# A change to a kernel

A Trainium2 kernel in raw Bass. Each change is traced through the code before it is run; then its result is given, and at the end why.

## The inputs

From the reference program:

~~~python
kernel_name = 'mk_seq_postln_d2_jaxref_r4_9a4b2d'
~~~

The reference program's inputs, by name, type and shape:

~~~text
L0_attn_x: float32 [2, 2048, 256]
L0_attn_rms1_w: float32 [256]
L0_attn_rms2_w: float32 [256]
L0_attn_in_proj_w: float32 [1024, 256]
L0_attn_conv_w: float32 [512, 4]
L0_attn_conv_b: float32 [512]
L0_attn_x_proj_w: float32 [48, 512]
L0_attn_dt_proj_w: float32 [512, 16]
L0_attn_dt_proj_b: float32 [512]
L0_attn_A_log: float32 [512, 16]
L0_attn_D_skip: float32 [512]
L0_attn_out_proj_w: float32 [256, 512]
L0_attn_fc1_w: float32 [512, 256]
L0_attn_fc1_b: float32 [512]
L0_attn_fc2_w: float32 [512, 512]
L0_attn_fc2_b: float32 [512]
L0_attn_fc3_w: float32 [256, 512]
L0_attn_fc3_b: float32 [256]
L0_ffn_Wr: float32 [256, 8]
L0_ffn_Wg: float32 [8, 256, 128]
L0_ffn_Wu: float32 [8, 256, 128]
L0_ffn_Wd: float32 [8, 128, 256]
L0_ffn_Sg: float32 [256, 256]
L0_ffn_Su: float32 [256, 256]
L0_ffn_Sd: float32 [256, 256]
L0_ffn_expert_bias: float32 [8]
L1_attn_Wq: float32 [256, 256]
L1_attn_Wk: float32 [256, 256]
L1_attn_Wv: float32 [256, 256]
L1_attn_Wo: float32 [256, 256]
L1_ffn_ln_g: float32 [256]
L1_ffn_ln_b: float32 [256]
L1_ffn_w_qkv_l: float32 [256, 1536]
L1_ffn_w_out_l: float32 [512, 256]
L1_ffn_null_q: float32 [256]
L1_ffn_rt_q: float32 [1, 256]
L1_ffn_rt_kv: float32 [1, 256]
L1_ffn_rms_g: float32 [256]
L1_ffn_w_q_h: float32 [256, 512]
L1_ffn_w_kv_h: float32 [256, 8, 128]
L1_ffn_null_kv: float32 [2, 8, 64]
L1_ffn_w_out_h: float32 [512, 256]
~~~

## The kernel

This version passes the check below. Parts that the changes do not touch are left out, as marked.

~~~python
import math
from contextlib import ExitStack
import concourse.bass as bass
from concourse import mybir
F32 = mybir.dt.float32
BF16 = mybir.dt.bfloat16
F32R = mybir.dt.float32r
I32 = mybir.dt.int32
U32 = mybir.dt.uint32
ALU = mybir.AluOpType
ACT = mybir.ActivationFunctionType
AXX = mybir.AxisListType.X
# ... lines 13 to 15 left out
BATCH, SEQ = 2, 2048
TOK = BATCH * SEQ
TILES = TOK // P
GT = 4
GN = GT * P
# ... lines 21 to 71 left out
def normalize(st, v, y, stat, mv, rstd, S, turn, i, X):
# ... lines 73 to 75 left out
    for j in range(GT):
        st.then(v.tensor_scalar(X[:, bass.ds(i * GT + j, 1), :].rearrange("p a d -> p (a d)"), y[:, j, :], mv[:, j, 0:1],
                                rstd[:, j:j + 1], ALU.subtract, ALU.mult))
    st.wait()
def load_rows(sp, x, X, groups):
    tiles = slice(groups.start * GT, groups.stop * GT)
# ... lines 82 to 119 left out
def mamba_phase(nc, X, K, I):
    with ExitStack() as ctx:
# ... lines 122 to 156 left out
        bank = [A.ps(f"bank{k}") for k in range(2)]
        S = {n: A.sem(n) for n in (
            "x_first", "x_rest", "w_in", "a_exp", "ln_one", "a_neg", "made", "diags", "front", "scan", "tail",
            "var1", "rstd1_done", "xs1_full", "turned1", "xT1_full", "halo", "u_proj", "u_out", "conv_done", "u_full", "dbc_done", "dbc_out",
            "bc_parts", "dt_raw", "ramp_out", "dt_abs", "ex_done", "w_done", "rest_done", "log_done",
            "dt_done", "wdt_done", "bc_ready", "b_spread", "c_spread", "decay_done", "c_copied", "drive_done", "scan_done", "read_done", "joined", "read_used",
            "gated", "mixed", "x1_full", "x1_added", "z_proj", "z_out", "var2", "rstd2_done", "xs2_full", "turned2", "xT2_full",
# ... lines 164 to 186 left out
        xg = lambda i, j: X[:, bass.ds(i * GT + j, 1), :].rearrange("p a d -> p (a d)")
# ... lines 188 to 198 left out
        def _(pool):
# ... lines 200 to 234 left out
            def adds(i):
                pool.wait_ge(S["x1_full"], 2 * (i + 1))
                xi = X[:, bass.ds(i * GT, GT), :]
# ... lines 238 to 419 left out
        def _(act):
# ... lines 421 to 427 left out
            def turned(name, gain, i):
                for hh in range(DH):
                    act.wait_ge(S["turned" + name], DH * i + hh + 1)
                    a.activation(xT[:, hh, :], bank[hh][:, :], ACT.Copy, scale=gain[:, hh:hh + 1]).then_inc(S[f"xT{name}_full"], 1)
            def projected(f):
                act.wait_ge(S["halo"], f + 1)
                for m in range(MB):
                    act.wait_ge(S["u_proj"], MB * f + m + 1)
                    a.activation(ubuf[:, m, CONV - 1:], bank[m % 2][:, :], ACT.Copy).then_inc(S["u_out"], 1)
# ... lines 437 to 458 left out
            def mixed(i, k):
                    act.wait_ge(S["mixed"], 2 * i + k + 1)
                    a.activation(xs[:, 2 * k:2 * k + 2, :], bank[k][:, :].rearrange("p (j d) -> p j d", d=D), ACT.Copy).then_inc(S["x1_full"], 1)
            def outputs(i, k):
                act.wait_ge(S["fc3"], 2 * i + 2 - k)
                a.activation(X[:, bass.ds(i * GT + 2 * k, 2), :], bank[k][:, :].rearrange("p (j d) -> p j d", d=D), ACT.Copy)\
                 .then_inc(S["y_out"], 1)
            def rows_out(f):
                act.wait_ge(S["dbc_done"], f + 1)
                a.activation(dbc, bank[0][0:48, :], ACT.Copy).then_inc(S["dbc_out"], 1)
# ... lines 469 to 478 left out
            def body(i, tail, front):
# ... lines 480 to 485 left out
                def copies(n):
# ... lines 487 to 489 left out
                    a.activation(cs[n % 2][:, :], spread_c[:, :], ACT.Copy).then_inc(S["c_copied"], 1)
# ... lines 491 to 550 left out
        def _(dve):
# ... lines 552 to 564 left out
            def carry(f):
                dve.wait_ge(S["conv_done"], MB * f)
                v.tensor_scalar(ubuf[:, :, 0:CONV - 1], ubuf[:, :, GN:GN + CONV - 1], goes_on[:, bass.ds(f, 1)], None,
# ... lines 568 to 615 left out
            def body(i, tail, front):
# ... lines 617 to 634 left out
                def keeps(n):
                    dve.wait_ge(S["scan_done"], NS * i + n + 1)
                    st.then(v.tensor_scalar(last[:, n, :], state[BUF[n]][:, :, GN - 1], goes_on[:, bass.ds(i + 1, 1)], None, ALU.mult))
# ... lines 638 to 706 left out
def moe_phase(nc, X, K, Wr, Wg, Wu, Wd, Sg, Su, Sd, expert_bias):
    with ExitStack() as ctx:
# ... lines 709 to 729 left out
        S = {n: A.sem(n) for n in sems}
# ... lines 731 to 755 left out
        def _(pool):
# ... lines 757 to 759 left out
            def fetch(i):
                nc.gpsimd.tensor_copy(xg[:, :, :], X[:, bass.ds(i * GT, GT), :]).then_inc(S["xg_full"], 1)
# ... lines 762 to 853 left out
        def _(act):
            def turned(i):
                for hh in range(DH):
                    act.wait_ge(S["turned"], DH * i + hh + 1)
                    nc.scalar.activation(xT[:, hh, :], gate[hh][:, :], ACT.Copy).then_inc(S["xT_full"], 1)
# ... lines 859 to 869 left out
            def rounded(i, n):
                act.wait_ge(S["h_high"], UNITS * i + n + 1)
                nc.scalar.activation(h2[0][:, order[n], :], raw[:, n % 2, :], ACT.Copy).then_inc(S["h_rounded"], 1)
            def x_rounded(i):
                for hh in range(DH):
                    act.wait_ge(S["x_high"], DH * i + hh + 1)
                    nc.scalar.activation(x2[0][:, hh, :], xraw[:, hh, :], ACT.Copy).then_inc(S["x_rounded"], 1)
            nc.scalar.preload_act_table_set("silu_and_others")
            def weights_rounded(ks):
                for k in ks:
                    act.wait_ge(S["w_high"], k + 1)
                    nc.scalar.activation(PIECES[k][1], raw[:, k % 2, :], ACT.Copy).then_inc(S["w_rounded"], 1)
# ... lines 882 to 893 left out
        def _(dve):
# ... lines 895 to 949 left out
            def writes(st, i):
                dve.wait_ge(S["rstd_done"], i + 1)
                for j in range(GT):
                    st.then(v.tensor_scalar(X[:, bass.ds(i * GT + j, 1), :].rearrange("p a d -> p (a d)"), y[:, j, :], mv[:, j, 0:1],
                                            rstd[:, j:j + 1], ALU.subtract, ALU.mult))
            def body(i, first_, last):
# ... lines 956 to 973 left out
                for b in range(2):
# ... lines 975 to 977 left out
                    v.tensor_tensor(out=y[:, 2 * b:2 * b + 2, :], in0=turn[b][:, :].rearrange("p (j d) -> p j d", d=D),
                                    in1=X[:, bass.ds(i * GT + 2 * b, 2), :], op=ALU.add).then_inc(S["y_done"], 1)
# ... lines 980 to 997 left out
HW = 512
HT = HW // P
CHUNKS = SEQ // P
KEYS = 2 * P
VT = CHUNKS + 1
def banded_phase(nc, X, K, tag, W, heads, scale, shift, valid, norm=None, add=None, out=None):
    twin = W["q"].shape[1] == HW // 2
# ... lines 1005 to 1008 left out
    KB, VW = (HT // 2, HW // 2) if twin else (HT, HW)
    block_of = lambda p, a: p // per * 2 + a
    key_block = lambda p, a: p // per if twin else block_of(p, a)
    base_of = lambda p: p % per * rows
    head = lambda p, a: 2 * p + a if twin else block_of(p, a) * per + p % per
    HR = P // 2
    high_at = lambda blk: blk % 2 * HR
    halo = P - shift
    with ExitStack() as ctx:
        A = Alloc(nc, ctx, tag)
        wq, wk, wv = A.sb("wq", [P, DH, VW]), A.sb("wk", [P, DH, VW]), A.sb("wv", [P, DH, VW])
        wo = A.sb("wo", [P, KB, D])
# ... lines 1021 to 1023 left out
        if twin:
            QT, QL, KT = A.sb("QT", [P, 2 * KB, SEQ]), A.sb("QL", [P, KB, SEQ]), A.sb("KT", [P, 2 * KB, P + SEQ], F32R)
            own2 = A.sb("own2", [P, P // width // 2])
            ql = [A.sb(f"ql{k}", [P, heads, P], F32R) for k in range(2)]
        else:
            QT, KT = A.sb("QT", [P, KB, SEQ]), A.sb("KT", [P, KB, P + SEQ])
# ... lines 1030 to 1034 left out
        qs = [A.sb(f"qs{k}", [P, heads, P], F32R if twin else F32) for k in range(2)]
# ... lines 1036 to 1038 left out
        raw, khigh = ([a[:, :, :].rearrange("p a j -> p (a j)") for a in some] for some in (prob, vs))
        probT = [A.sb(f"probT{k}", [P, 4, P]) for k in range(2)]
        nmax, sums, inv = ([A.sb(f"{n}{k}", [P, heads]) for k in range(2)] for n in ("nmax", "sums", "inv"))
        mixed, other = A.sb("mixed", [P, KB, P]), A.sb("other", [P, KB, P])
# ... lines 1043 to 1047 left out
        bank = [A.ps(f"bank{k}") for k in range(8)]
        score, turned, outT = bank[0:4], bank[4:6], bank[6:8]
        S = {n: A.sem(n) for n in (
            "w_in", "made", "xs_full", "turned", "xT_full", "proj", "proj_out", "v_done", "v_out", "halo", "var", "rstd_done",
            "q_copied", "v_copied", "masked", "scored", "maxed", "exped", "inverted", "scaled", "scaled2", "prob_turned", "probT_full", "outT_done",
            "mixed_full", "out_done", "y_done", "x_done", "picks", "picked0", "picked1",
            "var1", "rstd1_done", "last", "kept", "stored", "started", "groups", "q_high", "q_low", "k_high", "k_rounded", "k_low")}
# ... lines 1055 to 1061 left out
        VB = GN // VW
        VTILES = CHUNKS + (1 if halo else 0)
        VOUT = CHUNKS // VB + (1 if halo else 0)
        VGROUP = GT // VB
        BODIES = CHUNKS // 2
        AHEAD = 3 if twin else 2
        MIX, PROJECT, ADD, WRITE = (1, 3, 4, 6) if twin else (1, 2, 2, 3)
# ... lines 1069 to 1072 left out
        def _(sp):
# ... lines 1074 to 1077 left out
            if out is not None:
                rows_of = out.rearrange("b (t p) d -> p (b t) d", p=P)
                for g in range(GROUPS):
                    tiles = slice(g * GT, (g + 1) * GT)
# ... lines 1082 to 1085 left out
        def _(pool):
# ... lines 1087 to 1096 left out
            if twin:
# ... lines 1098 to 1101 left out
            made.chain(g.memset(edge[:, 0:shift], -BIG))
            if twin:
                made.chain(g.memset(raw[0], 0.0))
                made.chain(g.tensor_copy(KT[:, :, 0:shift], raw[0].rearrange("p (m j) -> p m j", j=shift)))
            else:
                made.chain(g.memset(KT[:, :, 0:shift], 0.0))
            if halo:
                made.chain(g.memset(edge[:, shift + SEQ:], -BIG))
                made.chain(g.memset(KT[:, :, shift + SEQ:], 0.0))
# ... lines 1111 to 1120 left out
            def prepare(b, cc, k, half=0):
# ... lines 1122 to 1125 left out
                if add:
                    g.tensor_copy(pick[k][:, :], add[1][:, bass.ds(c, 1)]).then_inc(S["picks"], 1)
                ins = alone_in(qs[k], QT[:, :, bass.ds(cc * P, P)], own2 if twin else own)
                if twin:
                    if isinstance(cc, int):
                        pool.wait_ge(S["q_low"], KB * SGROUPS * (b + 1))
                        pool.wait_ge(S["k_low"], KB * SGROUPS * (b + 1))
                        pool.wait_ge(S["k_rounded"], KB * SGROUPS * (b + 1))
                    ins = alone_in(ql[k], QL[:, :, bass.ds(cc * P, P)], own)
# ... lines 1135 to 1138 left out
                g.tensor_tensor(out=mask[k][:, :], in0=band[:, :], in1=edge[:, bass.ds(cc * P, KEYS)],
# ... lines 1140 to 1142 left out
                g.tensor_copy(vs[k][:, :, :], V[:, bass.ds(cc, 2), :]).then_inc(S["v_copied"], 1)
            def gather(k):
                if add:
                    g.indirect_dma_start(out=picked[k][:, :], out_offset=None, in_=add[0],
                                         in_offset=bass.IndirectOffsetOnAxis(ap=pick[k][:, 0:1], axis=0)).then_inc(S[f"picked{k}"], 16)
# ... lines 1148 to 1156 left out
            with pool.Fori(0, BATCH) as b:
# ... lines 1158 to 1161 left out
                else:
                    with pool.Fori(0, SGROUPS) as s:
                        i = b * SGROUPS + s
                        pool.wait_ge(S["turned"], DH * i)
                        g.tensor_copy(xs[:, :, :], X[:, bass.ds(i * GT, GT), :]).then_inc(S["xs_full"], 1)
                if twin:
                    pool.wait_ge(S["q_high"], KB * SGROUPS * (b + 1))
                else:
                    pool.wait_ge(S["proj_out"], 2 * KB * SGROUPS * (b + 1))
                pool.wait_ge(S["v_out"], VOUT * (b + 1))
# ... lines 1172 to 1180 left out
        def _(pe):
# ... lines 1182 to 1184 left out
            def values(n, nb, j, first):
                if j % VB == 0 and not first:
                    pe.wait_ge(S["v_out"], nb - 1)
                for hh in range(DH):
                    ins = t.matmul(bank[4 + j // VB % 2][:, j % VB * VW:(j % VB + 1) * VW], xT[:, hh, j * P:(j + 1) * P], wv[:, hh, :],
                                   start=(hh == 0), stop=(hh == DH - 1))
                if j % VB == VB - 1 or j == GT:
                    ins.then_inc(S["v_done"], 1)
            def scores(b, c, k, p, first=False):
                j = k * pairs + p
                n = b * CHUNKS + c
                pe.wait_ge(S["exped"], n * pairs + (0 if first else p - 3))
                if p == 0:
                    pe.wait_ge(S["q_copied"], n + 1)
                    pe.wait_ge(S["masked"], n + 1)
                t.matmul(score[j % 4][:, :], identb[:, :], mask[k][:, :].unsqueeze(1).to_broadcast([P, 2, KEYS]),
                         start=True, stop=False)
                for a in range(2):
                    out_ = score[j % 4][:, a * KEYS:(a + 1) * KEYS]
                    h = head(p, a)
                    if twin:
                        keys = KT[:, h * 2 // OWN, bass.ds(c * P, KEYS)]
                        t.matmul(out_, qs[k][:, h, :], keys, start=False, stop=False)
                        ins = t.matmul(out_, ql[k][:, h, :], keys, start=False, stop=(a == 1))
                    else:
                        ins = t.matmul(out_, qs[k][:, h, :], KT[:, key_block(p, a), bass.ds(c * P, KEYS)], start=False, stop=(a == 1))
                ins.then_inc(S["scored"], 1)
            def turns(b, c, k, p):
                j = k * pairs + p
                n = b * CHUNKS + c
                pe.wait_ge(S["scaled"], n * pairs + p + 1)
                if twin and shared(p):
                    pe.wait_ge(S["scaled2"], n * (pairs // SHARE) + p // SHARE + 1)
                if p >= 2 or k:
                    pe.wait_ge(S["probT_full"], n * pairs + p - 1)
                else:
                    pe.wait_ge(S["probT_full"], n * pairs)
                for kt in range(2):
                    for a in range(2):
                        ins = t.transpose(turned[j % 2][:, (2 * kt + a) * P:(2 * kt + a + 1) * P],
                                          prob[j % 4][:, a, kt * P:(kt + 1) * P], K["ident"][:, :])
                ins.then_inc(S["prob_turned"], 1)
            def mixes(b, c, k, p):
                j = k * pairs + p
                n = b * CHUNKS + c
                pe.wait_ge(S["probT_full"], n * pairs + p + 1)
                if p == 0:
                    pe.wait_ge(S["y_done"], n - 1) if k else pe.wait_ge(S["y_done"], b * CHUNKS + before(c))
                    pe.wait_ge(S["v_copied"], n + 1)
                base, m = base_of(p), block_of(p, 0)
                for a in range(1 if twin else 2):
                    for kt in range(2):
                        h = p if twin else head(p, a)
                        ins = t.matmul(outT[k][base:base + rows, (m + a) * P:(m + a + (2 if twin else 1)) * P], vs[k][:, kt, h * rows:(h + 1) * rows],
                                       probT[j % 2][:, 2 * kt:2 * kt + 2, :].rearrange("p a q -> p (a q)") if twin else probT[j % 2][:, 2 * kt + a, :],
                                       start=(kt == 0), stop=(kt == 1), tile_position=(0, base))
                ins.then_inc(S["outT_done"], 1)
            before = lambda c: c - 1 if not isinstance(c, int) or c else 0
            def project(n, k):
                pe.wait_ge(S["mixed_full"], n + 1)
                for m in range(KB):
                    ins = t.matmul(outT[k][:, 0:D], mixed[:, m, :], wo[:, m, :], start=(m == 0), stop=(m == KB - 1))
                ins.then_inc(S["out_done"], 1)
            def body(b, c2, first, last):
                for k in range(2):
                    c = c2 * 2 + k
                    n = b * CHUNKS + c
                    for p in range(pairs):
                        if p + AHEAD < pairs:
                            scores(b, c, k, p + AHEAD, first and not k and p + AHEAD < 4)
                        elif not (k and last):
                            scores(b, c + 1, 1 - k, p + AHEAD - pairs)
                        turns(b, c, k, p)
                        if p:
                            mixes(b, c, k, p - 1)
                        elif k or not first:
                            mixes(b, c - 1, 1 - k, pairs - 1)
                        if p == PROJECT and (k or not first):
                            project(n - 1, 1 - k)
            with pe.Fori(0, BATCH) as b:
                with pe.Fori(0, SGROUPS) as s:
                    i = b * SGROUPS + s
                    pe.wait_ge(S["xs_full"], i + 1)
                    for hh in range(DH):
                        for j in range(GT):
                            ins = t.transpose(bank[hh][:, j * P:(j + 1) * P], xs[:, j, hh * P:(hh + 1) * P], K["ident"][:, :])
                        ins.then_inc(S["turned"], 1)
                    pe.wait_ge(S["xT_full"], DH * (i + 1))
                    for j in range(GT):
                        values(0, b * VOUT + s * VGROUP + j // VB, j, j // VB < 2)
                    for m in range(2 * KB):
                        w = wq if m < KB else wk
                        pe.wait_ge(S["proj_out"], 2 * KB * i + max(m - 1, 0))
                        for hh in range(DH):
                            ins = t.matmul(bank[2 + m % 2][:, :], w[:, hh, (m % KB) * P:(m % KB + 1) * P], xT[:, hh, halo:halo + GN],
                                           start=(hh == 0), stop=(hh == DH - 1))
                        ins.then_inc(S["proj"], 1)
                if halo:
                    values(0, b * VOUT + CHUNKS // VB, GT, False)
                for p in range(AHEAD):
                    scores(b, 0, 0, p, True)
                body(b, 0, True, False)
                with pe.Fori(1, BODIES - 1) as c2:
                    body(b, c2, False, False)
                body(b, BODIES - 1, False, True)
                mixes(b, CHUNKS - 1, 1, pairs - 1)
                project(b * CHUNKS + CHUNKS - 1, 1)
        @block.scalar
        def _(act):
            a_ = nc.scalar
            act.wait_ge(S["w_in"], LOADED)
            act.wait_ge(S["made"], made_steps[0])
            def exps(n, k, p, first):
                j = k * pairs + p
                act.wait_ge(S["maxed"], n * pairs + p + 1)
                if j >= 4 or not first:
                    act.wait_ge(S["prob_turned"], n * pairs + p - 3)
                else:
                    act.wait_ge(S["prob_turned"], n * pairs)
                for a in range(2):
                    h = head(p, a)
                    ins = a_.activation(prob[j % 4][:, a, :], score[j % 4][:, a * KEYS:(a + 1) * KEYS], ACT.Exp,
                                        bias=nmax[k][:, h:h + 1], accum_out=sums[k][:, h:h + 1])
                ins.then_inc(S["exped"], 1)
            def scales(n, k, p):
                act.wait_ge(S["inverted"], n * pairs + p + 1)
                for a in range(1 if shared(p) else 2):
                    h = head(p, a)
                    now = prob[(k * pairs + p) % 4][:, a, :]
                    ins = a_.activation(now, now, ACT.Copy, scale=inv[k][:, h:h + 1])
                ins.then_inc(S["scaled"], 1)
            def body(b, c2, first, last):
                for k in range(2):
                    n = b * CHUNKS + c2 * 2 + k
                    for p in range(pairs):
                        exps(n, k, p, first)
                        if twin and p:
                            scales(n, k, p - 1)
                        elif twin and (k or not first):
                            scales(n - 1, 1 - k, pairs - 1)
            with act.Fori(0, BATCH) as b:
                with act.Fori(0, SGROUPS) as s:
                    i = b * SGROUPS + s
                    if halo:
                        act.wait_ge(S["halo"], i + b + 1)
                    for hh in range(DH):
                        act.wait_ge(S["turned"], DH * i + hh + 1)
                        dst = xT[:, hh, halo:halo + GN]
                        if norm:
                            ins = a_.activation(dst, bank[hh][:, :], ACT.Identity, scale=gain[:, hh:hh + 1], bias=bias[:, hh:hh + 1])
                        else:
                            ins = a_.activation(dst, bank[hh][:, :], ACT.Copy)
                        ins.then_inc(S["xT_full"], 1)
                    for m in range(2 * KB):
                        act.wait_ge(S["proj"], 2 * KB * i + m + 1)
                        if twin:
                            act.wait_ge(S["q_low" if m < KB else "k_low"], KB * i)
                            a_.activation(raw[m], bank[2 + m % 2][:, :], ACT.Copy).then_inc(S["proj_out"], 1)
                        elif m >= KB:
# ... lines 1344 to 1355 stand in the diff
                body(b, BODIES - 1, False, True)
                if twin:
                    scales(b * CHUNKS + CHUNKS - 1, 1, pairs - 1)
        @block.vector
        def _(dve):
            v = nc.vector
            dve.wait_ge(S["made"], made_steps[0])
            if twin:
                v.tensor_reduce(keep[:, :], own[:, :].rearrange("p (h a) -> p a h", a=2), AXX, ALU.max).then_inc(S["kept"], 1)
                dve.wait_ge(S["kept"], 1)
                v.tensor_scalar(keep[:, :], keep[:, :], 1 / scale, None, ALU.mult).then_inc(S["kept"], 1)
                dve.wait_ge(S["kept"], 2)
            both = lambda p: slice(head(p, 0), head(p, 1) + 1, head(p, 1) - head(p, 0))
            def maxes(n, k, p, first=False):
                j = k * pairs + p
                dve.wait_ge(S["scored"], n * pairs + p + 1)
                if p == 0:
                    dve.wait_ge(S["exped"], n * pairs if first else (n - 1) * pairs)
                hs = both(p)
                v.tensor_reduce(nmax[k][:, hs], score[j % 4][:, :].rearrange("p (a j) -> p a j", j=KEYS), AXX, ALU.max,
                                negate=True).then_inc(S["maxed"], 1)
            def copies(n, k, p, first):
                j = k * pairs + p
                dve.wait_ge(S["prob_turned"], n * pairs + p + 1)
                if p >= 2 or k:
                    dve.wait_ge(S["outT_done"], n * pairs + p - 1)
                else:
                    dve.wait_ge(S["outT_done"], n * pairs if first else n * pairs + p - 1)
                v.tensor_copy(probT[j % 2][:, :, :], turned[j % 2][:, :].rearrange("p (n q) -> p n q", q=P))\
                 .then_inc(S["probT_full"], 1)
            def invert(n, k, p):
                dve.wait_ge(S["exped"], n * pairs + p + 1)
                v.reciprocal(inv[k][:, both(p)], sums[k][:, both(p)]).then_inc(S["inverted"], 1)
                if twin and not shared(p):
                    return
                dve.wait_ge(S["inverted"], n * pairs + p + 1)
                for a in range(1 if twin else 0, 2):
                    h = head(p, a)
                    now = prob[(k * pairs + p) % 4][:, a, :]
                    ins = v.tensor_scalar(now, now, inv[k][:, h:h + 1], None, ALU.mult)
                ins.then_inc(S["scaled2" if twin else "scaled"], 1)
            def mix(n, k):
                dve.wait_ge(S["outT_done"], (n + 1) * pairs)
                blocks = outT[k][:, :].rearrange("p (m q) -> p m q", q=P)
                if not twin:
                    v.tensor_copy(mixed[:, :, :], blocks).then_inc(S["mixed_full"], 1)
                    return
                v.tensor_scalar(other[:, :, :], blocks[:, 1::2, :], keep[:, 1:2], None, ALU.mult).then_inc(S["last"], 1)
                dve.wait_ge(S["last"], n + 1)
                v.scalar_tensor_tensor(out=mixed[:, :, :], in0=blocks[:, 0::2, :], scalar=keep[:, 0:1], in1=other[:, :, :],
                                       op0=ALU.mult, op1=ALU.add).then_inc(S["mixed_full"], 1)
            ENDS = 4 if add else 3
            def adds(b, c, n, k):
                st = Steps(dve, S["started"], ENDS, n)
                xc = X[:, bass.ds(n, 1), :].rearrange("p a d -> p (a d)")
                dve.wait_ge(S["out_done"], n + 1)
                v.tensor_tensor(out=y[:, :], in0=outT[k][:, 0:D], in1=xc, op=ALU.add).then_inc(S["y_done"], 1)
                dve.wait_ge(S["y_done"], n + 1)
                if add:
                    dve.wait_ge(S[f"picked{k}"], 16 * (b * BODIES + pair_of(c) + 1))
                    st.chain(v.tensor_tensor(out=y[:, :], in0=y[:, :], in1=picked[k][:, :], op=ALU.add))
                statistics(st, v, lambda j: y[:, :], stat1, mv1, rstd1, 1)
                v.tensor_scalar(mv1[:, 0, 1:2], mv1[:, 0, 1:2], LN_EPS, None, ALU.add).then_inc(S["var1"], 1)
                st.close()
            def writes(n):
                xc = X[:, bass.ds(n, 1), :].rearrange("p a d -> p (a d)")
                dve.wait_ge(S["rstd1_done"], n + 1)
                v.tensor_scalar(xc, y[:, :], mv1[:, 0, 0:1], rstd1[:, 0:1], ALU.subtract, ALU.mult).then_inc(S["x_done"], 1)
            pair_of = lambda c: c[0] + c[1]
            def body(b, c2, first, last):
                for k in range(2):
                    n = b * CHUNKS + c2 * 2 + k
                    for p in range(pairs):
                        if p + AHEAD < pairs:
                            maxes(n, k, p + AHEAD)
                        elif not (k and last):
                            maxes(n + 1, 1 - k, p + AHEAD - pairs)
                        if p + 1 < pairs:
                            invert(n, k, p + 1)
                        elif not (k and last):
                            invert(n + 1, 1 - k, 0)
                        copies(n, k, p, first and not k)
                        if k or not first:
                            if p == MIX:
                                mix(n - 1, 1 - k)
                            if p == ADD:
                                adds(b, (c2, 0 if k else -1), n - 1, 1 - k)
                            if p == WRITE:
                                writes(n - 1)
            with dve.Fori(0, BATCH) as b:
                if halo:
                    v.memset(xT[:, :, 0:halo], 0.0).then_inc(S["halo"], 1)
                with dve.Fori(0, SGROUPS) as s:
                    i = b * SGROUPS + s
                    st = Steps(dve, S["groups"], (1 + 2 * GT) if norm else 0, i)
                    if norm:
                        dve.wait_ge(S["turned"], DH * i)
                        xj = lambda j: X[:, bass.ds(i * GT + j, 1), :].rearrange("p a d -> p (a d)")
                        statistics(st, v, xj, stat, mv, rstd, GT)
                        v.tensor_scalar(mv[:, :, 1], mv[:, :, 1], LN_EPS, None, ALU.add).then_inc(S["var"], 1)
                        dve.wait_ge(S["rstd_done"], i + 1)
                        for j in range(GT):
                            ins = v.tensor_scalar(xs[:, j, :], xj(j), mv[:, j, 0:1], rstd[:, j:j + 1], ALU.subtract, ALU.mult)
                        ins.then_inc(S["xs_full"], 1)
                    for j in range(VGROUP):
                        dve.wait_ge(S["v_done"], b * VOUT + s * VGROUP + j + 1)
                        v.tensor_copy(V[:, bass.ds(s * GT + j * VB + (0 if halo else 1), VB), :],
                                      bank[4 + j % 2][:, :].rearrange("p (n e) -> p n e", e=VW)).then_inc(S["v_out"], 1)
                    if twin:
                        for m in range(KB):
                            dve.wait_ge(S["proj_out"], 2 * KB * i + m + 1)
                            for blk in (2 * m, 2 * m + 1):
                                at = slice(high_at(blk), high_at(blk) + HR)
                                for to in (0, HR):
                                    ins = high(v, QT[to:to + HR, blk, bass.ds(s * GN, GN)], raw[m][at, :])
                            ins.then_inc(S["q_high"], 1)
                        dve.wait_ge(S["k_rounded"], KB * i)
# ... lines 1473 to 1478 stand in the diff
                                at = slice(high_at(blk), high_at(blk) + HR)
                                ins = low(v, QL[at, m, bass.ds(s * GN, GN)], raw[m][at, :], QT[at, blk, bass.ds(s * GN, GN)])
                            ins.then_inc(S["q_low"], 1)
                        for m in range(KB):
                            dve.wait_ge(S["k_high"], KB * i + m + 1)
                            for blk in (2 * m, 2 * m + 1):
                                at, to = (slice(r, r + HR) for r in (high_at(blk), HR - high_at(blk)))
                                ins = low(v, KT[to, blk, bass.ds(s * GN + shift, GN)], raw[KB + m][at, :], khigh[m][at, :])
                            ins.then_inc(S["k_low"], 1)
                    if halo:
                        v.tensor_copy(xT[:, :, 0:halo], xT[:, :, GN:GN + halo]).then_inc(S["halo"], 1)
                    st.close()
                if halo:
                    dve.wait_ge(S["v_done"], VOUT * (b + 1))
                    v.tensor_copy(V[:, CHUNKS, :], bank[4 + GT // VB % 2][:, :]).then_inc(S["v_out"], 1)
                for p in range(AHEAD):
                    maxes(b * CHUNKS, 0, p, True)
                invert(b * CHUNKS, 0, 0)
                body(b, 0, True, False)
                with dve.Fori(1, BODIES - 1) as c2:
                    body(b, c2, False, False)
                body(b, BODIES - 1, False, True)
                n = b * CHUNKS + CHUNKS - 1
                mix(n, 1)
                adds(b, (BODIES - 1, 0), n, 1)
                writes(n)
def sliding_phase(nc, X, K, I):
    def valid(g, made, band):
        made.chain(g.affine_select(out=band[:, :], in_=band[:, :], compare_op=ALU.is_ge, fill=-BIG, base=-1,
                                   pattern=[[1, KEYS]], channel_multiplier=-1))
        made.chain(g.affine_select(out=band[:, :], in_=band[:, :], compare_op=ALU.is_ge, fill=-BIG, base=P,
                                   pattern=[[-1, KEYS]], channel_multiplier=1))
    W = {n: I["L1_attn_W" + n] for n in "qkvo"}
    banded_phase(nc, X, K, "sw", W, heads=16, scale=0.25, shift=P, valid=valid)
LH, DHD = 8, 64
NQ, NKV = 256, 512
QT_, KVT = NQ // P, NKV // P
K_EFF = [min(n * 9 / 8, SEQ) for n in (NQ, NKV)]
ITERS = 50
UNROLL = 7
DT = 8
BT = SEQ // P
PROBLEMS = 2 * BATCH
ROUTES = ((0, QT_), (1, QT_), (2, KVT), (3, KVT))
RANKED = BATCH * (QT_ + KVT)
SLOT = lambda q, blk: q % BATCH * (QT_ + KVT) + (QT_ if q >= BATCH else 0) + blk
KEY_SCALE, KEY_LOW = 2.0 ** -38, 2.0 ** -63
KEY_HIGH = 2.0 ** -31 * (1 - 2.0 ** -24)
HOT, ROWS = 4, 8
DIGITS = 14
def route_block(nc, X, K, I, R):
    T = BT
    with ExitStack() as ctx:
        A = Alloc(nc, ctx, "ro")
        rt = A.sb("rt", [P, 2, D])
        prod = [A.sb(f"prod{k}", [P, DT, D]) for k in range(3)]
        s, d, ex = A.sb("s", [P, PROBLEMS, T]), A.sb("d", [P, PROBLEMS, T]), A.sb("ex", [P, PROBLEMS, T])
        part, na, m, mk, lnt = (A.sb(n, [P, PROBLEMS]) for n in ("part", "na", "m", "mk", "lnt"))
        top, diag = A.sb("top", [PROBLEMS, 1]), A.sb("diag", [PROBLEMS, PROBLEMS])
        logk, first = A.sb("logk", [P, PROBLEMS]), A.sb("first", [P, PROBLEMS])
        ones, before = A.sb("ones", [P, P]), A.sb("before", [P, P])
        kneg = A.sb("kneg", [P, PROBLEMS, 4])
        base = A.sb("base", [P, PROBLEMS, T])
        go_on = A.sb("go_on", [P, PROBLEMS, T])
        iota, ptok = A.sb("iota", [P, NKV]), A.sb("ptok", [P, 1])
        score, key = A.sb("score", [P, PROBLEMS, T]), A.sb("key", [P, PROBLEMS, T])
        digit = A.sb("digit", [P, 4], U32)
        cand, kept, cut = A.sb("cand", [P, PROBLEMS, 4]), A.sb("kept", [P, PROBLEMS, 4]), A.sb("cut", [P, PROBLEMS])
        less = A.sb("less", [P, PROBLEMS * 4, T])
        lt, eq, sel, incl, rank = (A.sb(n, [P, PROBLEMS, T]) for n in ("lt", "eq", "sel", "incl", "rank"))
        count = A.sb("count", [P, PROBLEMS * 4])
        vals = A.sb("vals", [P, PROBLEMS, T, 5], BF16)
        zeros = A.sb("zeros", [P, P], BF16)
        hot = [A.sb(f"hot{k}", [P, NKV], BF16) for k in range(HOT)]
        rows = A.sb("rows", [P, RANKED], U32)
        small, totals, tri, tot = (A.ps(n) for n in ("small", "totals", "tri", "tot"))
        acc = [A.ps(f"acc{k}") for k in range(KVT)]
        lists = (acc[0:QT_], acc[QT_:2 * QT_], (totals, tri, tot, small), acc)
        H = R["heavy"]
        loads = heavy_loads(I, H)
        S = {n: A.sem(n) for n in ("loaded", "zeroed", "heavy_in", "weighed", "summed_up", "spilled", "made", "dve", "maxed", "max_turned", "max_diag", "max_spread", "shifted", "exped",
                                   "summed", "totalled", "logged", "low", "scored", "counted", "tallied", "flagged", "placed", "ties",
                                   "chosen", "vals_full", "hot_full", "hot_used", "listed", "rows_full", "gathered")}
# ... lines 1562 to 1578 left out
        def _(pool):
# ... lines 1580 to 1594 left out
            for r in range(2):
                half = slice(r * BATCH, (r + 1) * BATCH)
# ... lines 1597 to 1613 left out
            for q, blocks in ROUTES:
                for blk in range(blocks):
                    n = SLOT(q, blk)
                    pool.wait_ge(S["rows_full"], q + 1)
                    g.indirect_dma_start(out=R["x"][:, n, :], out_offset=None, in_=xd,
                                         in_offset=bass.IndirectOffsetOnAxis(ap=rows[:, n:n + 1], axis=0)).then_inc(S["gathered"], 16)
            pool.wait_ge(S["gathered"], 16 * RANKED)
        @block.tensor
        def _(pe):
# ... lines 1623 to 1646 left out
            for q, blocks in ROUTES:
                if q == PROBLEMS - 1:
                    pe.wait_ge(S["rows_full"], 2)
                for blk in range(blocks):
                    t.matmul(lists[q][blk][:, 0:5], zeros[:, :], vals[:, q, 0, :], start=True, stop=False)
# ... lines 1652 to 1654 left out
                with pe.Fori(0, T // ROWS) as t8:
                    for t_ in range(ROWS):
                        k = t_ % HOT
                        pe.wait_ge(S["hot_full"], q * T + t8 * ROWS + t_ + 1)
                        for blk in range(blocks):
                            ins = t.matmul(lists[q][blk][:, 0:5], hot[k][:, blk * P:(blk + 1) * P],
                                           vals[:, q, bass.ds(t8 * ROWS + t_, 1), :].rearrange("p a c -> p (a c)"), start=False, stop=False)
                        ins.then_inc(S["hot_used"], 1)
                for blk in range(blocks):
                    ins = t.matmul(lists[q][blk][:, 0:5], zeros[:, :], vals[:, q, 0, :], start=False, stop=True)
                ins.then_inc(S["listed"], 1)
        @block.scalar
        def _(act):
            a_ = nc.scalar
            a_.preload_act_table_set("natural_log_exp_and_others")
            tiles = s[:, :, :].rearrange("p (r b) t -> p r (b t)", r=2)
            with act.Fori(0, TILES // DT // 2) as i2:
                for k in range(2):
                    i = i2 * 2 + k
                    act.wait_ge(S["weighed"], i + 1)
                    for j in range(DT):
                        ins = a_.activation(prod[1 + k][:, j, :], prod[1 + k][:, j, :], ACT.Copy, accum_out=tiles[:, 1, bass.ds(i * DT + j, 1)])
                    ins.then_inc(S["summed_up"], 1)
            with act.Fori(0, (ITERS - 1) // UNROLL) as i7:
                for u in range(UNROLL):
                    i = i7 * UNROLL + u
                    act.wait_ge(S["shifted"], i + 1)
                    a_.activation(ex[:, :, :], d[:, :, :], ACT.Exp).then_inc(S["exped"], 1)
                    act.wait_ge(S["totalled"], i + 1)
                    a_.activation(lnt[:, :], totals[:, 0:PROBLEMS], ACT.Ln).then_inc(S["logged"], 1)
            act.wait_ge(S["low"], 1)
            a_.activation(score[:, :, :], d[:, :, :], ACT.Exp).then_inc(S["scored"], 1)
        @block.vector
        def _(dve):
# ... lines 1689 to 1694 left out
            with dve.Fori(0, TILES // DT) as i:
                st = Steps(dve, S["dve"], 2, i)
                xg = X[:, bass.ds(i * DT, DT), :]
                st.chain(tt(out=prod[0][:, :, :], in0=xg, in1=each(rt[:, 0, :], DT), op=ALU.mult))
                st.chain(v.tensor_reduce(tiles[:, 0, bass.ds(i * DT, DT)], prod[0][:, :, :], AXX, ALU.add))
# ... lines 1700 to 1779 left out
            nq = slice(0, BATCH)
# ... lines 1781 to 1785 left out
            def listed(q, blocks):
                dve.wait_ge(S["listed"], q + 1)
                for blk in range(blocks):
                    n = SLOT(q, blk)
                    st.then(v.tensor_reduce(R["score"][:, n:n + 1], lists[q][blk][:, 0:3], AXX, ALU.add))
                    with nc.allow_low_precision(reason="whole numbers"):
                        ins = v.tensor_reduce(rows[:, n:n + 1], lists[q][blk][:, 3:5], AXX, ALU.add)
                ins.then_inc(S["rows_full"], 1)
            for q, blocks in ROUTES:
                with dve.Fori(0, T // ROWS) as t8:
                    for t_ in range(ROWS):
# ... lines 1797 to 1799 left out
                        v.tensor_scalar(hot[k][:, 0:blocks * P], iota[:, 0:blocks * P], rank[:, q, bass.ds(t8 * ROWS + t_, 1)], None,
# ... lines 1801 to 1816 left out
def heavy_block(nc, X, K, I, R):
    RT = QT_ + KVT
    with ExitStack() as ctx:
# ... lines 1820 to 1833 left out
        bank = [A.ps(f"bank{k}") for k in range(8)]
        score, turned, outT, nullT, small = bank[0:3], bank[3:5], bank[5], bank[6], bank[7]
        S = {n: A.sem(n) for n in (
            "made", "dve", "var", "rstd_done", "xs_full", "turned", "xT_full", "q_done", "q_out", "k_done", "k_out", "v_done",
            "v_out", "null_scored", "null_out", "scored", "maxed", "exped", "prob_turned", "probT_full", "outT_done", "null_shift",
# ... lines 1839 to 1843 left out
        def _(sp):
            with sp.Fori(0, BATCH) as b:
                for k in range(QT_):
                    sp.wait_ge(S["y_full"], b * QT_ + k + 1)
                    sp.dma_start(R["out"][bass.ds(b * NQ + k * P, P), :], y[k][:, :]).then_inc(S["stored"], 16)
# ... lines 1849 to 1865 left out
        def _(pe):
            t = nc.tensor
            pe.wait_ge(S["made"], made_steps[0])
            with pe.Fori(0, BATCH) as b:
# ... lines 1870 to 1889 left out
                for j in range(KVT):
                    if j >= 2:
                        pe.wait_ge(S["v_out"], KVT * b + j - 1)
# ... lines 1893 to 1897 left out
                pe.wait_ge(S["v_out"], KVT * (b + 1))
                for k in range(QT_):
                    c = b * QT_ + k
                    tokens = slice(k * P, (k + 1) * P)
                    def scores(h, ahead=0):
                        tokens = slice((k + ahead) * P, (k + ahead + 1) * P)
# ... lines 1904 to 1957 left out
        def _(act):
            a_ = nc.scalar
            with act.Fori(0, BATCH) as b:
                for hh in range(DH):
                    act.wait_ge(S["turned"], DH * b + hh + 1)
                    a_.activation(kvT[:, hh, :], bank[hh][:, :], ACT.Copy, scale=gain[:, hh:hh + 1]).then_inc(S["xT_full"], 1)
                for hh in range(DH):
                    a_.activation(qT[:, hh, :], bank[2][:, hh * NQ:(hh + 1) * NQ], ACT.Copy, scale=gain[:, hh:hh + 1]).then_inc(S["xT_full"], 1)
                for n in range(2):
                    act.wait_ge(S["q_done"], 2 * b + n + 1)
                    a_.activation(Q[:, 2 * n:2 * n + 2, :], bank[3 + n][:, :].rearrange("p (m q) -> p m q", m=2), ACT.Copy,
                                  scale=DHD ** -0.5).then_inc(S["q_out"], 1)
                for m in range(HT):
                    act.wait_ge(S["k_done"], HT * b + m + 1)
                    a_.activation(KK[:, m, :], bank[5 + m % 2][:, :], ACT.Copy).then_inc(S["k_out"], 1)
                for k in range(QT_):
                    c = b * QT_ + k
                    for h in range(LH):
# ... lines 1976 to 1978 left out
                        a_.activation(prob[h % 3][:, :], score[h % 3][:, :], ACT.Exp, bias=nmax[:, h:h + 1],
                                      accum_out=sums[:, h:h + 1]).then_inc(S["exped"], 1)
                    act.wait_ge(S["null_shift"], c + 1)
                    a_.activation(nprob[:, :], nprob[:, :], ACT.Exp).then_inc(S["null_exped"], 1)
                    act.wait_ge(S["inv_turned"], c + 1)
                    a_.activation(nprobT[:, :], small[0:LH, 0:P], ACT.Copy).then_inc(S["nprobT_full"], 1)
                    a_.activation(invT[:, :], small[0:LH, P:2 * P], ACT.Copy).then_inc(S["invT_full"], 1)
                    act.wait_ge(S["spread"], c + 1)
                    a_.activation(invs[:, :, :], small[:, :].rearrange("p (m q) -> p m q", q=P), ACT.Copy).then_inc(S["invs_full"], 1)
        @block.vector
        def _(dve):
            v = nc.vector
            with dve.Fori(0, BATCH) as b:
                st = Steps(dve, S["dve"], 2 * RT + 3 + QT_ * (LH + 2), b)
                row = lambda j: R["x"][:, bass.ds(b * RT + j, 1), :].rearrange("p a d -> p (a d)")
# ... lines 1994 to 2001 left out
                for j in range(KVT):
                    dve.wait_ge(S["v_done"], KVT * b + j + 1)
                    v.tensor_scalar(V[:, j, :], bank[j % 2][:, :], R["score"][:, bass.ds(b * RT + QT_ + j, 1)], None,
                                    ALU.mult).then_inc(S["v_out"], 1)
                for k in range(QT_):
# ... lines 2007 to 2041 left out
                    v.tensor_scalar(y[k][:, :], small[:, 0:D], R["score"][:, bass.ds(b * RT + k, 1)], None, ALU.mult).then_inc(S["y_full"], 1)
                st.close()
def routed_phase(nc, X, K, I, out):
# ... lines 2045 to 2049 left out
    with ExitStack() as ctx:
        R = {"xd": nc.dram_tensor("x_rows", (TOK, D), F32).ap(), "out": nc.dram_tensor("heavy_rows", (BATCH * NQ + 1, D), F32).ap(),
             "pick": ctx.enter_context(nc.sbuf_tensor("pick", [P, TILES], U32))}
# ... lines 2053 to 2061 left out
        W = {"q": qkv[:, 0:HW], "k": qkv[:, HW:2 * HW], "v": qkv[:, 2 * HW:], "o": w("w_out_l")}
        banded_phase(nc, X, K, "li", W, heads=LH, scale=DHD ** -0.5, shift=P // 2, valid=valid, norm=(w("ln_g"), w("ln_b")),
# ... lines 2064 to 2096 left out
~~~

## The check

Each version is built for the chip and then run in the instruction-level simulator with its race detector on. The run must end, and the outputs must be finite and agree with the reference within bounds. A version can fail by a data race, a semaphore race, a deadlock, NaN or inf, wrong values, a read of memory that it has not written, or a refusal by the build. The simulator fills memory that was never written with NaN and refuses most reads of bytes that still belong to an earlier tile.

## Change 1, to the kernel above

~~~diff
--- before.py
+++ after.py
@@ -1344,12 +1344,6 @@
                             a_.activation(KT[:, m - KB, bass.ds(s * GN + shift, GN)], bank[2 + m % 2][:, :], ACT.Copy).then_inc(S["proj_out"], 1)
                         else:
                             a_.activation(QT[:, m, bass.ds(s * GN, GN)], bank[2 + m % 2][:, :], ACT.Copy).then_inc(S["proj_out"], 1)
-                    for m in range(KB if twin else 0):
-                        act.wait_ge(S["k_high"], KB * i + m + 1)
-                        for blk in (2 * m, 2 * m + 1):
-                            at = slice(high_at(blk), high_at(blk) + HR)
-                            ins = a_.activation(KT[at, blk, bass.ds(s * GN + shift, GN)], khigh[m][at, :], ACT.Copy)
-                        ins.then_inc(S["k_rounded"], 1)
                 body(b, 0, True, False)
                 with act.Fori(1, BODIES - 1) as c2:
                     body(b, c2, False, False)
@@ -1473,6 +1467,12 @@
                         for m in range(KB):
                             dve.wait_ge(S["proj_out"], 2 * KB * i + KB + m + 1)
                             high(v, khigh[m], raw[KB + m]).then_inc(S["k_high"], 1)
+                        for m in range(KB):
+                            dve.wait_ge(S["k_high"], KB * i + m + 1)
+                            for blk in (2 * m, 2 * m + 1):
+                                at = slice(high_at(blk), high_at(blk) + HR)
+                                ins = v.tensor_copy(KT[at, blk, bass.ds(s * GN + shift, GN)], khigh[m][at, :])
+                            ins.then_inc(S["k_rounded"], 1)
                         for m in range(KB):
                             dve.wait_ge(S["q_high"], KB * i + m + 1)
                             for blk in (2 * m, 2 * m + 1):
~~~

### Trace

1. Hunk 1 (scalar engine): removes, after the projection copies of each group, a loop over `m` in `KB`. It waited on `k_high`, copied `khigh[m][at, :]` into `KT[at, blk, ...]` with ACT Copy, and incremented `k_rounded`.
Hunk 2 (vector engine): adds the same loop with `v.tensor_copy`, between the `high(v, khigh[m], raw[KB + m])` loop and the `q_low` loop. Same buffers, indices and counts; it stands inside `if twin:`.

2. Shapes. In twin, `VW` = 256 and `KB` = 2. `khigh` views `vs`, read by `vs[k][:, kt, ...]` with kt in 0..1, so 2 x 256 = 512 = `GN` columns. `KT` is `[P, 4, P + SEQ]` F32R. For blk 0, `high_at` gives 0 and rows 0-63; for blk 1, rows 64-127. Source and destination partitions match. Columns at s = 3 are 1536 + shift to 2048 + shift, inside 128 + 2048 for shift = 128.

3. Is a VectorE copy into F32R legal? Everything is in SBUF with one input, so neither the PSUM rules nor the rule for two inputs in different quadrants applies. The kernel already writes `KT` by `g.tensor_copy(KT[:, :, 0:shift], raw[0]...)` on Pool and by `low(v, KT[to, ...])` on VectorE. VectorE computes in fp32 inside, as ScalarE does, so the copied value is the same high part. The body of `high` and the dtype line of `vs` are left out. The operation stays a plain copy to the same output dtype, so nothing printed changes the value.

4. Read after write on one engine: the Trainium skill's VectorE page says the pipeline drain does not make this safe without a semaphore. The added copy reads `khigh[m]`, written just before. Group 0: `k_high` goes 1, 2; the copies wait for 1, then 2. Group 1 waits for 3, 4; group 7 for 15, 16. `dve.wait_ge(S["k_high"], KB * i + m + 1)` closes it.

5. Does `k_rounded` still count right? Two increments per group, on the blk 2m+1 copy; the blk 2m copy precedes it in VectorE's strict FIFO. At i = 0 the wait `KB * i` is 0; at i = 1 it is 2, made by the same engine in group 0; at i = 7 it is 14. No self-wait asks for a later increment. Pool needs `KB * SGROUPS * (b + 1)` = 8 after batch 0 and 16 after batch 1, both reached.

6. Deadlock across engines: in group i VectorE needs `proj_out` up to 4i + 4. ACT needs `proj`, and `q_low`/`k_low` at 2i, the last two from earlier groups. PE's projection needs `proj_out` at 4i + max(m - 1, 0). ACT no longer waits on VectorE inside the group, so an edge is gone and no cycle is added.

7. Did ACT's removed `k_high` wait protect something? ACT can now enter group i + 1 early. `raw[0..1]` is guarded by `q_low` at 2(i + 1) and `raw[2..3]` by `k_low` at 2(i + 1), both after VectorE's last reads. `xT` is rewritten only after `turned`, which PE issues after group i's projections; PE matmuls complete in order. After group 3, ACT enters `exps`, which overwrites `prob`, aliased by `raw`. It waits for `maxed`, from a VectorE instruction behind every `low`; `maxed` also follows `scored`, `q_copied` and Pool's waits on `q_low` and `k_low`.

8. Readers of `KT`: PE scores wait for `q_copied`. It covers the work of `prepare`, whose integer-`cc` branch waits for `k_low` and `k_rounded`. The increment's line is left out, but the printed `ins = alone_in(ql[k], ...)` stands after those waits. Later chunks of the batch need no new value, the full batch count being already met.
Writers of `KT` in batch 1: the added copy in group 4 follows `k_high`, which follows `proj_out`, then `proj`, queued on PE after batch 0's last score. Old reads are finished.

9. Alias `khigh`/`vs`: Pool's `g.tensor_copy(vs[k]...)` stands after its `k_rounded` wait, so the moved reads are complete. Batch 1's `high` into `khigh` again follows PE's batch 0 mixes through `proj`. Within a batch, group i + 1 rewrites `khigh` after `k_rounded` at 2(i + 1), and after the older `low` reads through its `proj_out` wait, which ACT posts only behind `k_low` at 2(i + 1).

10. Against the neighbours: `low(v, KT[to, ...])` writes the opposite 64 rows from the copy (`HR - high_at(blk)`), so bytes are disjoint. `low` into `QL` reads `raw[m]` and `QT`, untouched. The non-twin call executes neither version of the loop.

11. Forecast: no fault found. The riskiest access is the new VectorE read of `khigh[m]` directly behind its write, closed by the added `k_high` wait; the next is PE's read of `KT`, closed by Pool's `k_rounded` wait. The small remaining doubt is the unseen dtype handling of `high`. The version should pass, with VectorE doing more work.

Verdict before the run: it passes the check (chance of passing: 94 in 100).

### Result

The version failed with a data race.

~~~text
PsumBankConflict: PSUM bank conflict (core 0): PE WRITE(sw_bank4) and the earlier DVE READ(sw_bank4) both use PSUM bank 4, partitions 0-31, and nothing orders them: the earlier instruction is DVE instruction #1990 and engine PE is only synchronized with DVE instructions through #1987.
Prior Instruction I-6965 : DVE TensorCopy out=[dt.float32@sw_V_set:R[DVE_tmp_6974][[4352, 128], [1, 512]]] in=[dt.float32@sw_bank4_set:[[512, 128], [1, 512]]]  update:S[sw_v_out]++1
Current Instruction I-5297 :  PE Matmult wait:S[sw_xT_full]>=R[PE_tmp_5294] out=[dt.float32@sw_bank4_set:[[512, 128], [1, 256]]] in=[dt.float32@sw_wv_set:[[512, 128], [1, 256]], dt.float32@sw_xT_set:[[1024, 128], [1, 128]]] start_tensor_calc=True stop_tensor_calc=False tile_size=(128, 128) tile_position=(0, 0) 
~~~

## Trying a fix

PE's first value matmul of a group overwrites `sw_bank4` while DVE's `V` copy, instruction #1990, is not known to be finished; PE's view ends at #1987. In twin, `GN` / `VW` makes `VB` = 2, so `j // VB` is 0 or 1 and `values` always gets `first` true: it never waits for `v_out`. Before the change, ACT waited for `k_high` in group i, behind both `V` copies in VectorE's queue, and only then filled `xT` for group i + 1, so `xT_full` carried the order. Hunk 1 removed that wait; `q_low` and `k_low` at `KB * i` cover only earlier groups. Bank 5 has the same gap. A repair must order PE behind all `V` copies of earlier groups, namely `b * VOUT + s * VGROUP` counts of `v_out`. A wait in PE protects both banks directly and leaves the copies on VectorE.

~~~diff
--- before.py
+++ after.py
@@ -1271,4 +1271,5 @@
                         ins.then_inc(S["turned"], 1)
                     pe.wait_ge(S["xT_full"], DH * (i + 1))
+                    pe.wait_ge(S["v_out"], b * VOUT + s * VGROUP)
                     for j in range(GT):
                         values(0, b * VOUT + s * VGROUP + j // VB, j, j // VB < 2)
~~~

In twin the wait asks for 0, 2, 4, 6, then 8 to 14: exactly the `V` copies of earlier groups, so both banks are free. Those copies need only `v_done` from earlier groups, so no cycle arises. Without twin, `VGROUP` is 4 and `VOUT` includes the halo copy, so its counts fit too. Banks 0 to 3 keep their `xT_full`, `proj_out` and `q_copied` waits. The small risk is another order that the removed `k_high` wait carried through a left-out line. Chance of passing: 92 in 100.

The patched version passed the check.

The run confirms that the added `v_out` wait cures the bank race; the patched version was not run on a chip. It keeps the copies on VectorE. It also makes bank 4's write wait for the bank 5 copy, as the removed `k_high` wait did. A wait inside `values` could order each bank alone. "need only `v_done` from earlier groups" is too narrow: in VectorE's queue these copies also stand behind older waits, such as `proj_out`.

## Why change 1 failed

The deciding rule, from the message and the PSUM page of the Trainium skill, is that accesses of different engines to one bank and quadrant must be ordered. Before the change, a wait on a third engine, ACT, carried that order. The chip does not arbitrate: an overlap raises an error and corrupts reads, and a late copy would read new values. Whether timing produces either on a chip was not run.

The trace in hindsight. Step 7 went wrong. It asked "Did ACT's removed `k_high` wait protect something?" and checked `raw`, `xT` and `prob`, but not PSUM banks 4 and 5. Step 6 had noted that "an edge is gone", yet tested it only for deadlock. No step visited `values`, whose printed call passes `j // VB < 2` as `first`. The forecast of step 11, that no fault was found and that the version should pass, fell with step 7; neither access that it ranked as riskiest was the one that raced.

Between groups of one batch the other PE gates do not help: `xs_full` comes from Pool after PE's own `turned`, and `proj_out` comes from ACT, whose waits reach only the groups before the last one. Between the batches Pool's wait for `v_out` at `VOUT * (b + 1)` gives the order through `xs_full`.

The non-twin call shows the contrast: there `act.wait_ge(S["halo"], i + b + 1)` orders ACT behind DVE's `V` copies. The counts 8 and 16 for `k_rounded` in step 5 hold, and the patched version leaves them as they were.

To carry over. When work and its wait move off an engine, trace every semaphore that engine later posts to its waiters, and check whether the removed wait transitively protected their buffers. Include PSUM banks that the moved code never names.
